# A change to a kernel

A Trainium2 kernel in raw Bass. Each change is traced through the code before it is run; then its result is given, and at the end why.

## The inputs

From the reference program:

~~~python
kernel_name = 'mk_seq_postln_d1_jaxref_r4_6d01df'
~~~

The reference program's inputs, by name, type and shape:

~~~text
L0_attn_x: float32 [16, 512, 256]
L0_attn_Wq: float32 [256, 256]
L0_attn_bq: float32 [256]
L0_attn_Wk: float32 [256, 256]
L0_attn_bk: float32 [256]
L0_attn_Wv: float32 [256, 256]
L0_attn_bv: float32 [256]
L0_attn_Wo: float32 [256, 256]
L0_attn_bo: float32 [256]
L0_ffn_wqkv: float32 [2, 256, 1536]
L0_ffn_q_scale: float32 [2, 64]
L0_ffn_k_scale: float32 [2, 64]
L0_ffn_wo: float32 [2, 512, 256]
L0_ffn_ln_g: float32 [2, 256]
L0_ffn_ln_b: float32 [2, 256]
L0_ffn_w1: float32 [2, 256, 1364]
L0_ffn_b1: float32 [2, 1364]
L0_ffn_w2: float32 [2, 682, 256]
L0_ffn_b2: float32 [2, 256]
~~~

## The kernel

This version passes the check below. Parts that the changes do not touch are left out, as marked.

~~~python
from contextlib import ExitStack
import numpy as np
import concourse.bass as bass
from concourse import mybir
F32 = mybir.dt.float32
F32R = mybir.dt.float32r
BF16 = mybir.dt.bfloat16
ACT = mybir.ActivationFunctionType
ALU = mybir.AluOpType
AX = mybir.AxisListType
P = 128
SEQS, SEQ, CH = 16, 512, 256
TILES = SEQ // P
CT = CH // P
HEADS, HDIM = 16, 16
JH = HEADS // CT
UNITS = TILES * TILES
EPS = 1e-5
TERMS = [(0, 0), (0, 1), (1, 0), (1, 1), (0, 2), (2, 0), (1, 2), (2, 1)]
def need(engine, sem, value):
    if not (isinstance(value, int) and value <= 0):
        engine.wait_ge(sem, value)
def lagged(n, u, lag, steps):
    return (n, 0, u - lag) if u >= lag else (n - 1, 1, u - lag + steps)
def exists(n):
    return not isinstance(n, int) or 0 <= n < SEQS
def less_at_of(ready_at, u):
    return [(i, 1) for i in range(4) if u == ready_at[i] + 2] + [(i, 0) for i in range(4) if u == ready_at[i] + 1]
def head_attention(nc, ctx, x_in, w, x_out, consts, W0=None, raw=None):
    ident, identr, half = consts["ident"], consts["identr"], consts["minus_half"]
    minus_identb = consts["minus_identb"]
    def sb(name, shape, dtype=F32):
        return ctx.enter_context(nc.sbuf_tensor("a_" + name, shape, dtype))
    def sem(name):
        return ctx.enter_context(nc.semaphore("a_" + name))
    def bank(name, shape=(P, 512)):
# ... lines 37 to 44 stand in the diff
    xT = sb("xT", [P, CT, SEQ])
    parts = [sb(f"parts{i}", [P, 3, CT, SEQ], BF16) for i in range(2)]
    qk8 = [[sb(f"{n}8{i}", [P, JH, CT, SEQ], BF16) for n in "qk"] for i in range(2)]
    v_pad = [sb(f"v{i}", [P, TILES, HEADS // 2, 64]) for i in range(2)]
    NE = 4
    probs = [sb(f"p{i}", [P, HEADS, P]) for i in range(NE)]
# ... lines 51 to 57 stand in the diff
    stats, carrier, mv = sb("stats", [P, 6]), sb("carrier", [P, 1]), [sb(f"mv{i}", [P, 2]) for i in range(2)]
    vareps, rstd, shift = ([sb(f"{n}{i}", [P, 1]) for i in range(2)] for n in ("ve", "rs", "sh"))
    normed = [sb(f"n{i}", [P, CH]) for i in range(2)]
    S = bank("S", (P, HEADS, P))
    O = bank("O", (P, CT + 1, P))
# ... lines 63 to 69 stand in the diff
    s_x = sem("x_loaded")
    s_xr = [sem(f"x_rows_loaded{i}") for i in range(2)]
    s_bo = sem("bias_terms")
    s_bor = sem("bias_rows")
    s_pz = sem("vpad_zeroed")
    s_pt = sem("proj_psum")
# ... lines 76 to 78 left out
    s_vv = sem("v_evacuated")
    s_pack = [[sem(f"packed_{n}{i}") for n in "qk"] for i in range(2)]
    s_S = sem("scores")
    s_hm = sem("half_max")
    s_nm = sem("negmax")
# ... lines 84 to 87 left out
    s_lz = sem("ln_z")
# ... lines 89 to 92 left out
    s_av = sem("av")
    s_oT = sem("oT")
    s_Y = sem("Y")
# ... lines 96 to 102 left out
    T_AT, V_AT, V_OUT_AT = 0, (12, 13, 14, 14), (14, 15)
    QK_AT = ((1, 2), (4, 5), (6, 8), (9, 10))
    READY_AT = tuple(at[1] for at in QK_AT)
    PARTS = 3
    DVE_HEADS = 12
    PACK_AT = tuple(u + 2 for u in READY_AT)
    X_AT = 2
    LAST_LAG = 9
# ... lines 111 to 121 stand in the diff
    def less_count(n, i, part):
        return 8 * n + LESS.index((i, part)) + 1
    def parts_at(u):
        first = [(i, part) for i in range(4) if u == READY_AT[i] + 1 for part in range(2)]
        last = [(i, 2) for i in range(4) if u == READY_AT[i] + 2]
        return first[:1] + last + first[1:]
    def part_count_order():
        order = [(i, part) for u in range(UNITS) for i, part in parts_at(u)]
        return order
    ORDER = part_count_order()
    LESS = [(i, part) for u in range(UNITS) for i, part in less_at_of(READY_AT, u)]
    def units_of(n):
        return range(UNITS if exists(n) else LAST_LAG + 1)
    @block.sync
    def _(sp):
# ... lines 137 to 143 left out
        def pack(n, par, i):
            which, ot = divmod(i, CT)
            sp.wait_ge(s_part, part_count(n, i, 2))
            for t, (of_k, of_q) in enumerate(TERMS):
                part = of_k if which else of_q
                sp.dma_start(qk8[par][which][16 * t:16 * t + 16, :, ot], parts[which][:, part, ot]
                             ).then_inc(s_pack[par][which], 16)
        for dst, name in ((wq, "Wq"), (wk, "Wk"), (wv, "Wv"), (wo, "Wo")):
# ... lines 152 to 163 stand in the diff
        sp.wait_ge(s_pt, CT)
        load_x(1)
        for i in range(4):
            pack(0, 0, i)
        def one(n, par, r):
            for u in units_of(n):
                if u == X_AT and exists(n) and exists(n + 2):
                    sp.wait_ge(s_pt, 8 * (n + 1) + CT)
                    load_x(n + 2)
                if u % TILES == TILES - 1 and exists(n):
                    load_rows(n, u // TILES)
                if u in PACK_AT and exists(n) and exists(n + 1):
                    pack(n + 1, 1 - par, PACK_AT.index(u))
                nn, back, uu = lagged(n, u, 9, UNITS)
                if uu % TILES == TILES - 1 and exists(nn):
                    qt = uu // TILES
                    sp.wait_ge(s_n, TILES * nn + qt + 1)
                    sp.dma_start(x_out[bass.ts(nn, 1), qt * P:(qt + 1) * P, :].rearrange("a p c -> p (a c)"),
                                 normed[qt % 2][:]).then_inc(s_out[qt % 2], 16)
        sequences(sp, one)
        for i in range(2):
            sp.wait_ge(s_out[i], 16 * SEQS * TILES // 2)
# ... lines 186 to 188 left out
    def _(pool):
        def sum_heads(n, u):
            U = UNITS * n + u
            e = probs[u % NE]
            need(pool, s_zt, 2 * U)
            pool.wait_ge(s_exp, 4 * U + 4)
            nc.gpsimd.tensor_tensor(z8[:], e[:, 0:8], e[:, 8:16], ALU.add).then_inc(s_zt, 1)
            pool.wait_ge(s_zt, 2 * U + 1)
            need(pool, s_z, U - 3)
            nc.gpsimd.tensor_tensor(z4[u % 4][:], z8[:, 0:4], z8[:, 4:8], ALU.add).then_inc(s_zt, 1)
        def normalise(n, u):
            e = probs[u % NE][:, DVE_HEADS:]
            pool.wait_ge(s_zi, UNITS * n + u + 1)
            nc.gpsimd.tensor_tensor(e, e, zinv[u % 2][:].unsqueeze(1).to_broadcast([P, HEADS - DVE_HEADS, P]),
                                    ALU.mult).then_inc(s_pp, 1)
        def rstd_of(n, qt):
# ... lines 205 to 207 left out
            nc.gpsimd.tensor_tensor(rstd[qt % 2][:], vareps[qt % 2][:], half[:, 0:1], ALU.pow).then_inc(s_rs, 1)
        nc.gpsimd.memset(ones_b[:], 1.0).then_inc(s_pz, 1)
        for i in range(2):
            nc.gpsimd.memset(v_pad[i][:], 0.0).then_inc(s_pz, 1)
        def one(n, par, r):
            for u in units_of(n):
                nn, back, uu = lagged(n, u, 3, UNITS)
                if exists(nn):
                    normalise(nn, uu)
                if exists(n):
                    sum_heads(n, u)
                nn, back, uu = lagged(n, u, 7, UNITS)
                if uu % TILES == TILES - 1 and exists(nn):
                    rstd_of(nn, uu // TILES)
        sequences(pool, one)
    @block.scalar
    def _(act):
        def evacuate_xT(n):
# ... lines 226 to 231 stand in the diff
                act.wait_ge(s_pt, 8 * n + 3 + i)
            else:
                act.wait_ge(s_less, less_count(n, i, part - 1))
            nc.scalar.activation(parts[which][:, part, ot], B[ot][:], ACT.Identity,
                                 bias=(bq, bk)[which][:, ot:ot + 1]).then_inc(s_part, 1)
        def ln_of_z(n, u):
            U = UNITS * n + u
            act.wait_ge(s_z, U + 1)
            need(act, s_zp, U)
            nc.scalar.activation(ln_z[:], Z, ACT.Ln, scale=1.0 / Z_SCALE).then_inc(s_lz, 1)
            act.wait_ge(s_lz, U + 1)
            need(act, s_pp, U - 1)
            nc.scalar.activation(zinv[u % 2][:], ln_z[:], ACT.Exp, scale=-1.0).then_inc(s_zi, 1)
        def zinv_to_psum(n, u):
            U = UNITS * n + u
            need(act, s_av, U)
            nc.scalar.activation(ZI, ln_z[:], ACT.Exp, scale=-1.0).then_inc(s_zp, 1)
        nc.scalar.preload_act_table_set("natural_log_exp_and_others")
        act.wait_ge(s_w, 16 * 8)
# ... lines 251 to 256 stand in the diff
            need(act, s_out[qt % 2], 16 * (2 * nn + qt // 2))
            nc.scalar.activation(normed[qt % 2][:], resid[qt % 2][:], ACT.Identity, bias=shift[qt % 2][:, 0:1],
                                 scale=rstd[qt % 2][:, 0:1]).then_inc(s_n, 1)
        def one(n, par, r):
            for u in units_of(n):
                if exists(n):
                    U = UNITS * n + u
                    need(act, s_av, U - NE + 1)
                    for b in range(4):
                        hs = slice(4 * b, 4 * b + 4)
                        act.wait_ge(s_sub, 4 * U + b + 1)
                        nc.scalar.activation(probs[u % NE][:, hs], S[:, hs], ACT.Exp, scale=HDIM ** -0.5).then_inc(s_exp, 1)
                nn, back, uu = lagged(n, u, 2, UNITS)
                if exists(nn):
                    ln_of_z(nn, uu)
                parts_now = parts_at(u) if exists(n) and exists(n + 1) else []
                if exists(n) and exists(n + 1) and u == T_AT + 1:
                    evacuate_xT(n + 1)
                for i, part in parts_now[:-1]:
                    part_of_qk(n + 1, i, part)
                nn, back, uu = lagged(n, u, 3, UNITS)
                if uu % TILES == TILES - 1 and exists(nn):
                    qt = uu // TILES
                    act.wait_ge(s_av, UNITS * nn + uu + 1)
                    need(act, s_Y, TILES * nn + qt - 1)
                    nc.scalar.activation(oT[qt % 2][:], O[:, 0:CT], ACT.Copy, scale=1.0 / Z_SCALE).then_inc(s_oT, 1)
                nn, back, uu = lagged(n, u, 2, UNITS)
                if exists(nn):
                    zinv_to_psum(nn, uu)
                for i, part in parts_now[-1:]:
                    part_of_qk(n + 1, i, part)
# ... lines 288 to 337 stand in the diff
                if residual_now:
                    qt = ur // TILES
                    dve.wait_ge(s_Y, TILES * nr + qt + 1)
                    dve.wait_ge(s_xr[qt % 2], 16 * (2 * nr + qt // 2 + 1))
                    need(dve, s_n, TILES * nr + qt - 1)
                    nc.vector.tensor_tensor(resid[qt % 2][:], Y, x_res[qt % 2][:], ALU.add).then_inc(s_r, 1)
                if exists(nn):
                    dve.wait_ge(s_zp, UNITS * nn + uu + 1)
                    e = probs[uu % NE][:, :DVE_HEADS]
                    nc.vector.tensor_tensor(e, e, ZI.unsqueeze(1).to_broadcast([P, DVE_HEADS, P]),
                                            ALU.mult).then_inc(s_p, 1)
                nn, back, uu = lagged(n, u, 8, UNITS)
                if uu % TILES == TILES - 1 and exists(nn):
# ... lines 351 to 356 left out
                nn, back, uu = lagged(n, u, 7, UNITS)
                if uu % TILES == TILES - 1 and exists(nn):
# ... lines 359 to 362 left out
                    nc.vector.bn_aggr(mv[qt % 2][:], stats[:]).then_inc(s_st, 1)
                    dve.wait_ge(s_st, 3 * m + 2)
                    nc.vector.tensor_scalar(vareps[qt % 2][:], mv[qt % 2][:, 1:2], EPS, None, ALU.add).then_inc(s_st, 1)
                nn, back, uu = lagged(n, u, 6, UNITS)
                if uu % TILES == TILES - 1 and exists(nn):
# ... lines 368 to 375 stand in the diff
        def piece_free(n, piece):
            if piece < 2:
                need(pe, s_vv, 2 * n - 1 + piece)
            elif piece < 4:
                pe.wait_ge(s_xT, 2 * n + piece - 1)
            else:
                pe.wait_ge(s_part, part_count(n, piece - 4, PARTS - 1))
        def transpose_x(n):
            for ct in range(CT):
                piece_free(n, ct)
                for t in range(TILES):
                    last = nc.tensor.transpose(B[ct][:, t * P:(t + 1) * P], x_tok[:, t, ct * P:(ct + 1) * P], ident[:])
                last.then_inc(s_pt, 1)
        def project_qk(n, i, k):
# ... lines 390 to 394 left out
            last = nc.tensor.matmul(B[ot][:], (wq, wk)[which][:, k, ot * P:(ot + 1) * P], xT[:, k],
                                    start=(k == 0), stop=(k == CT - 1), skip_group_check=True)
            if k == CT - 1:
                last.then_inc(s_pt, 1)
        def less_part(n, i, part):
            which, ot = divmod(i, CT)
            pe.wait_ge(s_part, part_count(n, i, part))
            nc.tensor.matmul(B[ot][:], minus_identb[:], parts[which][:, part, ot], start=False, stop=True,
                             skip_group_check=True).then_inc(s_less, 1)
        def project_v(n, tile, k):
# ... lines 405 to 419 stand in the diff
            last.then_inc(s_Y, 1)
        def scores_bank(n, par, r, u, b):
            U = UNITS * n + u
            if u == 0 and b == 0:
                for of in s_pack[par]:
                    pe.wait_ge(of, PACKED * (r + 1))
            qt, kt = u // TILES, u % TILES
            q8, k8 = qk8[par]
            need(pe, s_exp, 4 * U - 3 + b)
            for h in range(4 * b, 4 * b + 4):
                last = nc.tensor.matmul(S[:, h], k8[:, h % JH, h // JH, kt * P:(kt + 1) * P],
                                        q8[:, h % JH, h // JH, qt * P:(qt + 1) * P],
                                        start=(h % 4 == 0), stop=(h % 4 == 3))
            if b % 2 == 1:
                last.then_inc(s_S, 1)
        def less_max(U, u):
            pe.wait_ge(s_nm, U + 1)
            for b in range(4):
                nc.tensor.matmul(S[:, 4 * b:4 * b + 4], identr[:],
                                 negmax[u % 2][:].unsqueeze(1).to_broadcast([P, 4, P]),
                                 start=False, stop=True, skip_group_check=True).then_inc(s_sub, 1)
        def times_v(nn, uu, pn, part):
            qt, kt = uu // TILES, uu % TILES
            t, e = divmod(part, 2)
            if part == 0:
                if kt == 0:
                    need(pe, s_oT, TILES * nn + qt)
                pe.wait_ge(s_p, UNITS * nn + uu + 1)
                if uu == 0:
                    pe.wait_ge(s_vv, 2 * nn + 2)
            if part == 2 * (DVE_HEADS // JH):
                pe.wait_ge(s_pp, UNITS * nn + uu + 1)
            for g in range(4):
                last = nc.tensor.matmul(
                    O[32 * g:32 * g + 32, t], v_pad[pn][:, kt, 4 * t + g, 32 * e:32 * e + 32],
                    probs[uu % NE][:, JH * t + 2 * g + e], start=(kt == 0 and t == 0 and e == 0),
                    stop=(kt == TILES - 1 and e == 1 and t == 1), tile_position=(0, 32 * g),
                    skip_group_check=True)
            if part == 3:
                last.then_inc(s_av, 1)
        def sum_z(nn, uu, pair):
            U = UNITS * nn + uu
            if pair == 0:
                need(pe, s_lz, U)
                pe.wait_ge(s_zt, 2 * U + 2)
            for j in (2 * pair, 2 * pair + 1):
                last = nc.tensor.matmul(Z, ident[:], z4[uu % 4][:, j], start=(j == 0), stop=(j == 3),
                                        skip_group_check=True)
            if pair == 1:
                last.then_inc(s_z, 1)
        pe.wait_ge(s_w, 16 * 8)
        pe.wait_ge(s_x, 16)
        transpose_x(0)
        for i in range(4):
            for k in range(CT):
# ... lines 475 to 484 stand in the diff
            for u in units_of(n):
                ahead = exists(n) and exists(n + 1)
                if exists(n):
                    less_max(UNITS * n + u, u)
                nn, _, uu = lagged(n, u, 2, UNITS)
                if exists(nn):
                    nr, _, ur = lagged(n, u, 5, UNITS)
# ... lines 492 to 508 stand in the diff
                        less_part(n + 1, i, part)
                nn, back, uu = lagged(n, u, 3, UNITS)
                if exists(nn):
                    for part in range(4):
                        times_v(nn, uu, par if not back else 1 - par, part)
# ... lines 514 to 519 stand in the diff
                        transpose_x(n + 1)
                    for i in range(4):
                        for k in range(CT):
                            if QK_AT[i][k] == u:
                                project_qk(n + 1, i, k)
                    for tile in range(TILES):
                        for k in range(CT):
                            if V_AT[tile] == u:
                                project_v(n + 1, tile, k)
        sequences(pe, one)
def make_constants(nc, ctx):
    def sb(name, shape, dtype=F32):
        return ctx.enter_context(nc.sbuf_tensor("c_" + name, shape, dtype))
    c = {"ident": sb("ident", [P, P]), "identr": sb("identr", [P, P], F32R),
         "identb": sb("identb", [P, P], BF16), "minus_identb": sb("minus_identb", [P, P], BF16),
         "minus_half": sb("half", [P, 16])}
    s_i = ctx.enter_context(nc.semaphore("c_identity"))
    with nc.Block() as block:
        @block.gpsimd
        def _(pool):
# ... lines 540 to 545 left out
        def _(dve):
# ... lines 547 to 552 left out
LAYERS = 2
LHEADS, LDIM = 8, 64
INNER = LHEADS * LDIM
HID = int(CH * 4 * 2 / 3)
# ... lines 557 to 559 left out
ALL_SEQS = LAYERS * SEQS
ALL_TILES = ALL_SEQS * TILES
# ... lines 562 to 564 left out
def layer_of(n):
    return n // SEQS
def load_layer(nc, ctx, tag):
    def sb(name, shape, dtype=F32):
        return ctx.enter_context(nc.sbuf_tensor(f"w{tag}_" + name, shape, dtype))
    return {"o": sb("o", [P, IH, CH]), "w2": sb("w2", [P, CHUNKS, CH]),
# ... lines 571 to 573 left out
def load_raw(engine, stage, w, j, sem):
    name, layer = SPLITS[j]
    src = w[name][layer].rearrange("(k p) o -> p k o", p=P)
    engine.dma_start(stage[:, :, 0:src.shape[-1]], src).then_inc(sem, 16)
def start_layer_loads(engine, dst, w, layer, sem):
    full = (CHUNKS - 1) * HC
    def load(out, src):
        engine.dma_start(out, src).then_inc(sem, 16)
# ... lines 582 to 588 left out
def layers(nc, ctx, x_a, x_b, y_out, w, W, raw, consts):
    ident, half, identb = consts["ident"], consts["minus_half"], consts["identb"]
    def sb(name, shape, dtype=F32):
        return ctx.enter_context(nc.sbuf_tensor("b_" + name, shape, dtype))
# ... lines 593 to 596 left out
    x_tok = [sb(f"x{i}", [P, TILES, CH]) for i in range(2)]
    x2 = [sb(f"x2{i}", [P, TILES, CH]) for i in range(2)]
# ... lines 599 to 639 left out
    x0 = [sb(f"x0{i}", [P, 2, CH]) for i in range(2)]
# ... lines 641 to 643 left out
    X = [bank(f"X{i}") for i in range(3)]
    SB = bank("S", (P, 4, 2 * P))
    M = bank("M")
    F = [bank(f"F{i}", (P, 2, 2 * P)) for i in range(2)]
    s_w = sem("weights")
# ... lines 649 to 674 left out
    s_S = sem("scores")
# ... lines 676 to 709 left out
    def split_at(n, w_):
        return {(0, 2): 1, (SEQS - 1, 2): 2, (SEQS, 3): 3}.get((n, w_)) if isinstance(n, int) else None
# ... lines 712 to 716 left out
    def gated(engine, unit, n, w_, t):
        h, _, m = output_half(n, w_)
# ... lines 719 to 721 left out
        engine.wait_ge(s_ge, 2 * m + h + 1)
        engine.wait_ge(s_Fa, 3 * (TILES * m + 2 * h + 2))
        unit.tensor_tensor(a_sb[h][0:HC, 0:CHUNKS - 1, cols], a_sb[h][0:HC, 0:CHUNKS - 1, cols],
                           g_sb[h][0:HC, 0:CHUNKS - 1, cols], ALU.mult)
        unit.tensor_tensor(a_sb[h][0:LAST, CHUNKS - 1, cols], a_sb[h][0:LAST, CHUNKS - 1, cols],
                           g_sb[h][0:LAST, CHUNKS - 1, cols], ALU.mult).then_inc(s_um[t], 1)
    def tile_exists(t):
        return not isinstance(t, int) or 0 <= t < ALL_TILES
# ... lines 730 to 745 stand in the diff
    def _(sp):
        def load_x(n, par, r, layer):
            src = x_a if layer == 0 else x_b
            s = n - layer * SEQS
            sp.dma_start(x_tok[par][:], src[bass.ts(s, 1), :, :].rearrange("a (t p) c -> p (a t) c", p=P)
                         ).then_inc(s_x[par], 16)
        start_layer_loads(sp, W[1], w, 1, s_w)
        sp.dma_start(base_tab[:], w["tab"].rearrange("(t p) k d -> p t k d", p=P)).then_inc(s_w, 16)
        H = LDIM // 2
        for layer in range(LAYERS):
            for i, name in enumerate(("q_scale", "k_scale")):
                row = w[name][layer]
                sp.dma_start(srow[layer][:, 2 * i], row.partition_broadcast(P)).then_inc(s_w, 16)
                swapped = w[name + "_swapped"][layer]
                sp.dma_start(srow[layer][:, 2 * i + 1], swapped.partition_broadcast(P)).then_inc(s_w, 16)
        load_x(0, 0, 0, 0)
        def one(n, par, r, layer):
            for w_ in range(TILES):
                T = TILES * n + w_
                j = {(0, 0): 1, (0, 3): 2, (SEQS - 1, 3): 3}.get((n, w_)) if isinstance(n, int) else None
                if j is not None:
                    sp.wait_ge(s_split, j)
                    load_raw(sp, raw, w, j, s_raw)
                n1, w1 = back(n, w_, 1)
                if tile_exists(T - 1):
                    p1 = par if w_ >= 1 else 1 - par
                    sp.wait_ge(s_x2, T)
                    src = x2[p1][:, w1, P:CH]
                    for lo, hi in ((0, 112), (112, 127)):
                        sp.dma_start(hs[lo + 1:hi + 1, w1], src[lo:hi]).then_inc(s_sh[w1], 16)
                    if w1 < TILES - 1:
                        sp.dma_start(hs[0:1, w1 + 1], src[127:128]).then_inc(s_sh[w1], 16)
                if w_ % 2 == 0:
                    h, d, m = finished_half(n, w_)
                    if seq_exists(m):
                        if layer(-d) == LAYERS - 1:
                            sp.wait_ge(s_y, 2 * (m - SEQS) + h + 1)
                            dst, src, s = y_out, y[h], m - SEQS
                        else:
                            sp.wait_ge(s_xo, 4 * m + 2 * h + 2)
                            dst, src, s = x_b, xo[h], m
                        sp.dma_start(dst[bass.ts(s, 1), h * 2 * P:(h + 1) * 2 * P, :].rearrange("a (t p) c -> p (a t) c", p=P),
                                     src[:]).then_inc(s_stored[h], 16)
                if w_ == (2 if isinstance(n, int) and n == SEQS + 1 else 1) and seq_exists(n + 1) and seq_exists(n):
                    need(sp, s_x2, TILES * n)
                    if isinstance(n, int) and SEQS <= n + 1 <= SEQS + 2:
                        for h in range(2):
                            sp.wait_ge(s_stored[h], 16 * (n - SEQS + 2 if n + 1 < SEQS + 2 else SEQS))
                    load_x(n + 1, 1 - par, None, layer(1))
                if w_ % 2 == 1:
                    h, d, m = output_half(n, w_)
                    if seq_exists(m) and layer(-d) == LAYERS - 1:
                        sp.wait_ge(s_stored[h], 16 * m)
                        sp.dma_start(x0[h][:], x_a[bass.ts(m - SEQS, 1), h * 2 * P:(h + 1) * 2 * P, :]
                                     .rearrange("a (t p) c -> p (a t) c", p=P)).then_inc(s_x0[h], 16)
                if isinstance(n, int) and n == ALL_SEQS + 1 and w_ == 2:
                    break
        sequences(sp, one)
        for h in range(2):
            sp.wait_ge(s_stored[h], 16 * ALL_SEQS)
    @block.gpsimd
    def _(pool):
        def rotate(t):
            pool.wait_ge(s_rot, 2 * t + 1)
            nc.gpsimd.tensor_tensor(t1[0][:], t1[0][:], t2[0][:], ALU.add).then_inc(s_qr, 1)
            pool.wait_ge(s_rot, 2 * t + 2)
            nc.gpsimd.tensor_tensor(t1[1][:], t1[1][:], t2[1][:], ALU.add).then_inc(s_ks, 1)
        def spread_inverses(t):
            pool.wait_ge(s_ri, t + 1)
            need(pool, s_R, t)
            nc.gpsimd.tensor_tensor(sq[:, 1], rinv[:].unsqueeze(2).to_broadcast([P, LHEADS, LDIM]),
                                    one_col[:].unsqueeze(2).to_broadcast([P, LHEADS, LDIM]), ALU.mult).then_inc(s_rw, 1)
        def norms(t, p):
# ... lines 819 to 823 left out
            nc.gpsimd.tensor_tensor(newton[:], newton[:], three_halves[:], ALU.add).then_inc(s_nw, 1)
# ... lines 825 to 843 left out
        def one(n, par, r, layer):
            for w_ in range(TILES):
                T = TILES * n + w_
                if tile_exists(T - 1):
                    spread_inverses(T - 1)
                if tile_exists(T - 2):
                    slot = (w_ - 2) % TILES
                    cols = slice(slot * P, (slot + 1) * P)
                    pool.wait_ge(s_hne, T - 1)
                    nc.gpsimd.tensor_tensor(hnT[:, LOW, :, cols], hnT32[:], hnT[:, HIGH, :, cols], ALU.subtract
                                            ).then_inc(s_hnl, 1)
                if tile_exists(T + 1):
                    rotate(T + 1)
                if tile_exists(T + 1):
                    norms(T + 1, (w_ + 1) % 2)
                if w_ % 2 == 0:
                    h, d, m = finished_half(n, w_)
                    if seq_exists(m) and layer(-d) == LAYERS - 1:
                        j = 2 * (m - SEQS) + h
                        pool.wait_ge(s_fs, 6 * j + 6)
                        nc.gpsimd.tensor_tensor(frstd[:, :, 0], fve[:, :, 0], half[:, 0:2], ALU.pow).then_inc(s_fr, 1)
                if tile_exists(T - 1):
                    p = (w_ + 1) % 2
                    pool.wait_ge(s_st, 4 * (T - 1) + 4)
                    need(pool, s_hn, T - 2)
                    nc.gpsimd.tensor_tensor(rstd[p][:, 0:1], ve[p][:, 0:1], half[:, 0:1], ALU.pow).then_inc(s_rs, 1)
                if w_ % 2 == 0:
                    gated(pool, nc.gpsimd, n, w_, 1)
                if isinstance(n, int) and n == ALL_SEQS + 1 and w_ == 2:
                    break
        sequences(pool, one)
    @block.scalar
    def _(act):
        def evacuate_hT(T, w_):
            act.wait_ge(s_hT, T + 2)
            if tile_exists(T + 1):
# ... lines 880 to 883 left out
                nc.scalar.activation(hT1[1 - p][:, HIGH, 0:1], last_col, ACT.Copy).then_inc(s_hTe, 1)
        def evacuate_hnT(T, n, w_, layer):
# ... lines 886 to 888 left out
            if tile_exists(T - 2):
# ... lines 890 to 892 left out
                for ct in range(CT):
                    for dst in (hnT[:, HIGH, ct, w2_ * P:(w2_ + 1) * P], hnT32[:, ct]):
                        last = nc.scalar.activation(dst, X[2][:, (2 + ct) * P:(3 + ct) * P], ACT.Identity,
                                                    bias=W2["ln_b"][:, ct:ct + 1], scale=W2["ln_g"][:, ct:ct + 1])
# ... lines 897 to 903 left out
        def squares(t):
            act.wait_ge(s_q, t + 1)
            need(act, s_ss, 2 * t - 1)
            nc.scalar.activation(sq[:, 0], X[0][:], ACT.Square).then_inc(s_sq, 1)
            act.wait_ge(s_k, t + 1)
            nc.scalar.activation(sq[:, 1], X[1][:], ACT.Square).then_inc(s_sq, 1)
# ... lines 910 to 915 left out
        def evacuate_v(t, w_):
            act.wait_ge(s_v, t + 1)
            need(act, s_AV, t - 2)
            nc.scalar.activation(v[:, w_], X[2][:], ACT.Copy).then_inc(s_ve, 1)
        def gate(T, i, w_, layer):
# ... lines 921 to 923 left out
            nc.scalar.activation(g_sb[w_ // 2][0:rows, c], F[i % 2][0:rows, 1], ACT.Identity,
                                 bias=W[layer(-1)]["b1"][0:rows, 1, c:c + 1]).then_inc(s_Fg, 1)
        def split_high(j):
            need(act, s_raw, 16 * j)
            if j == 2:
                act.wait_ge(s_v, TILES * SEQS)
            if j == 3:
                act.wait_ge(s_F, 3 * TILES * SEQS)
            src, high, _ = split_weights(j)
            nc.scalar.activation(high, src, ACT.Copy).then_inc(s_high, 1)
        split_high(0)
        act.wait_ge(s_w, WEIGHTS)
# ... lines 936 to 941 left out
        def one(n, par, r, layer):
            for w_ in range(TILES):
# ... lines 944 to 948 left out
                if live:
                    act.wait_ge(s_qkT, 2 * T + 1)
                    nc.scalar.activation(qT[:, HIGH], X[0][:].rearrange("p (b q) -> p b q", q=P), ACT.Copy).then_inc(s_qkTe, 1)
# ... lines 952 to 958 left out
                if tile_exists(T - 1):
                    act.wait_ge(s_AV, T)
                    nc.scalar.activation(oU[:], M[:].rearrange("p (b q) -> p b q", q=P), ACT.Copy).then_inc(s_oU, 1)
# ... lines 962 to 999 left out
        def exps(T, w_, hf):
            act.wait_ge(s_nb, 2 * T + hf + 1)
            for e in range(2):
                for ps in range(2):
                    i, h = 2 * e + ps, 4 * hf + 2 * ps + e
                    last = nc.scalar.activation(probs[hf][:, i, keys(w_)], SB[:, i, keys(w_)], ACT.Exp,
                                                bias=nb[hf][:, i:i + 1], scale=rn[w_ % 2][:, h:h + 1],
                                                accum_out=rs[w_ % 2][:, h:h + 1])
            last.then_inc(s_pr, 1)
        def evacuate_PT(w_, hf):
            nc.scalar.activation(PT[hf][:, :, keys(w_)], SB[:, :, keys(w_)], ACT.Copy).then_inc(s_PTe, 1)
        sequences(act, one)
    @block.vector
    def _(dve):
        def rot_products(t, w_, layer):
            for i in range(2):
                dve.wait_ge(s_sq, 2 * t + i + 1)
                need(dve, s_qkT, 2 * t - 1 + i)
                src = X[i][:].rearrange("p (h d) -> p h d", d=LDIM)
# ... lines 1019 to 1031 left out
        def scale_k(t, p):
            dve.wait_ge(s_rn, t + 1)
            nc.vector.tensor_tensor(t1[1][:], t1[1][:], rn[p][:, LHEADS:2 * LHEADS].unsqueeze(2)
                                    .to_broadcast([P, LHEADS, LDIM]), ALU.mult).then_inc(s_kr, 1)
# ... lines 1036 to 1040 left out
        def row_max(T, w_, hf):
            cols = slice(0, P) if w_ == 0 else slice(0, 2 * P)
            dve.wait_ge(s_S, 2 * T + hf + 1)
            nc.vector.tensor_reduce(out=mx[:], in_=SB[:, :, cols], axis=AX.X, op=ALU.max).then_inc(s_mx, 1)
# ... lines 1045 to 1049 left out
        def value(T, i, w_, layer):
# ... lines 1051 to 1053 left out
            nc.vector.tensor_scalar(a_sb[w_ // 2][0:rows, c], F[i % 2][0:rows, 0],
                                    W[layer(-1)]["b1"][0:rows, 0, c:c + 1], None, ALU.add).then_inc(s_Fa, 1)
        def split_low(j):
            dve.wait_ge(s_high, j + 1)
            src, high, low = split_weights(j)
            nc.vector.tensor_tensor(low, src, high, ALU.subtract).then_inc(s_split, 1)
# ... lines 1060 to 1070 left out
        dve.wait_ge(s_w, WEIGHTS)
        for layer in range(LAYERS):
# ... lines 1073 to 1078 left out
        def one(n, par, r, layer):
            for w_ in range(TILES):
# ... lines 1081 to 1106 left out
                if tile_exists(T - 1):
# ... lines 1108 to 1110 left out
                    nc.vector.tensor_tensor(x2[p1][:, w1_], M[:, 0:CH], x_tok[p1][:, w1_], ALU.add).then_inc(s_x2, 1)
# ... lines 1112 to 1127 left out
                if tile_exists(T - 1):
# ... lines 1129 to 1139 left out
                    nc.vector.tensor_scalar(ve[q][:, 0:1], mv[q][:, 1:2], EPS, None, ALU.add).then_inc(s_st, 1)
                h, d, m = output_half(n, w_)
                if seq_exists(m):
# ... lines 1143 to 1146 left out
                    nc.vector.tensor_tensor(xo[h][:, t], F[1][:, t], x2[pm][:, 2 * h + t], ALU.add).then_inc(s_xo, 1)
# ... lines 1148 to 1154 left out
        def final_stats(m, h):
            j = 2 * (m - SEQS) + h
            dve.wait_ge(s_xo, 4 * m + 2 * h + 2)
            dve.wait_ge(s_x0[h], 16 * (m - SEQS + 1))
            nc.vector.tensor_tensor(xo[h][:], xo[h][:], x0[h][:], ALU.add).then_inc(s_fs, 1)
# ... lines 1160 to 1167 left out
            nc.vector.tensor_scalar(fve[:, :, 0], fmv[:, :, 1], EPS, None, ALU.add).then_inc(s_fs, 1)
# ... lines 1169 to 1177 left out
    def _(pe):
# ... lines 1179 to 1201 left out
        def projection_ready(t, layer):
            pe.wait_ge(s_hTl, t + 1)
            if isinstance(t, int) and t % (TILES * SEQS) == 0:
                pe.wait_ge(s_split, SPLITS.index(("wqkv", layer)) + 1)
# ... lines 1206 to 1217 left out
        def scores(T, w_, hf):
# ... lines 1219 to 1221 left out
            for e in range(2):
                nc.tensor.matmul(SB[:, 2 * e:2 * e + 2, cols], identb[:],
                                 m.unsqueeze(1).to_broadcast([P, 2, cols.stop]), start=True, stop=False,
                                 skip_group_check=True)
# ... lines 1226 to 1234 left out
            last.then_inc(s_S, 1)
# ... lines 1236 to 1256 left out
        def hidden(T, i, w_, layer):
            f = 3 * (T - TILES) + i
            c, hf = 3 * (w_ % 2) + i, w_ // 2
            if i == 0:
                if w_ % 2 == 0:
                    pe.wait_ge(s_hnl, T - 2)
                if isinstance(T, int) and T % (TILES * SEQS) == TILES:
                    pe.wait_ge(s_split, SPLITS.index(("w1", layer(-1))) + 1)
# ... lines 1265 to 1280 left out
        pe.wait_ge(s_w, WEIGHTS)
# ... lines 1282 to 1288 left out
        def one(n, par, r, layer):
# ... lines 1290 to 1371 left out
def build(nc, w, y_out):
    x_a = nc.dram_tensor("x_after_heads", (SEQS, SEQ, CH), F32).ap()
    x_b = nc.dram_tensor("x_after_layer", (SEQS, SEQ, CH), F32).ap()
# ... lines 1375 to 1414 left out
~~~

## The check

Each version is built for the chip and then run in the instruction-level simulator with its race detector on. The run must end, and the outputs must be finite and agree with the reference within bounds. A version can fail by a data race, a semaphore race, a deadlock, NaN or inf, wrong values, a read of memory that it has not written, or a refusal by the build. The simulator fills memory that was never written with NaN and refuses most reads of bytes that still belong to an earlier tile.

## Change 1, to the kernel above

~~~diff
--- before.py
+++ after.py
@@ -37,8 +37,9 @@
         return ctx.enter_context(nc.psum_tensor("a_" + name, list(shape), F32))
     wq, wk, wv, wo = (sb(n, [P, CT, CH]) for n in ("wq", "wk", "wv", "wo"))
     bq, bk = (sb(n, [P, CT]) for n in ("bq", "bk"))
-    bv_rows, bo_row = sb("bv", [P, CH]), sb("bo", [1, CH])
-    bo_terms, bo_rest, bo_rows = sb("bo_t", [1, 3, CH], BF16), sb("bo_r", [1, 2, CH]), sb("bo_b", [3, CH], BF16)
+    OUT, VALUE = 0, 1
+    b_row, b_rest = sb("b_row", [1, 2, CH]), sb("b_rest", [1, 2, 2, CH])
+    b_terms, b_rows = sb("b_terms", [1, 3, 2, CH], BF16), sb("b_rows", [3, 2, CH], BF16)
     ones_b = sb("ones_b", [3, P], BF16)
     x_tok = sb("x", [P, TILES, CH])
     x_res = [sb(f"xr{i}", [P, CH]) for i in range(2)]
@@ -51,7 +52,7 @@
     z8, z4 = sb("z8", [P, 8, P]), [sb(f"z4{i}", [P, 4, P]) for i in range(4)]
     zinv = [sb(f"zi{i}", [P, P]) for i in range(2)]
     negmax = [sb(f"nm{i}", [P, P], F32R) for i in range(2)]
-    low_max = sb("low_max", [P, P])
+    half_max = sb("half_max", [P, 2, P])
     ln_z = sb("ln_z", [P, P])
     oT = [sb(f"oT{i}", [P, CT, P]) for i in range(2)]
     resid = [sb(f"r{i}", [P, CH]) for i in range(2)]
@@ -63,7 +64,7 @@
     ZI = O[:, CT]
     YZ = bank("YZ", (P, 2, CH))
     Y = YZ[:, 0]
-    Z, HM = YZ[:, 1, :P], YZ[:, 1, P:]
+    Z = YZ[:, 1, :P]
     B = [bank("B0"), bank("B1")]
     s_w = sem("weights_loaded")
     s_w0 = sem("next_weights_loaded")
@@ -111,11 +112,7 @@
     Z_SCALE = 4.0
     block = ctx.enter_context(nc.Block())
     def sequences(engine, one):
-        one(0, 0, 0)
-        with engine.Fori(0, (SEQS - 4) // 2) as i:
-            one(2 * i + 1, 1, i)
-            one(2 * i + 2, 0, i + 1)
-        for n in range(SEQS - 3, SEQS + 1):
+        for n in range(SEQS + 1):
             one(n, n % 2, n // 2)
     def part_count(n, i, part):
         return PARTS * 4 * n + ORDER.index((i, part)) + 1
@@ -152,12 +149,12 @@
             sp.dma_start(dst[:], w[name].rearrange("(k p) o -> p k o", p=P)).then_inc(s_w, 16)
         sp.dma_start(bq[:], w["bq"]).then_inc(s_w, 16)
         sp.dma_start(bk[:], w["bk"]).then_inc(s_w, 16)
-        sp.dma_start(bv_rows[:], w["bv"].partition_broadcast(P)).then_inc(s_w, 16)
-        sp.dma_start(bo_row[:], w["bo"].unsqueeze(0)).then_inc(s_w, 16)
+        sp.dma_start(b_row[:, OUT], w["bo"].unsqueeze(0)).then_inc(s_w, 16)
+        sp.dma_start(b_row[:, VALUE], w["bv"].unsqueeze(0)).then_inc(s_w, 16)
         load_x(0)
         sp.wait_ge(s_bo, 5)
         for t in range(3):
-            sp.dma_start(bo_rows[t:t + 1], bo_terms[0:1, t]).then_inc(s_bor, 16)
+            sp.dma_start(b_rows[t:t + 1], b_terms[0:1, t]).then_inc(s_bor, 16)
         if W0 is not None:
             start_layer_loads(sp, W0, w, 0, s_w0)
             load_raw(sp, raw, w, 0, s_w0)
@@ -226,6 +223,14 @@
             for ct in range(CT):
                 act.wait_ge(s_pt, 8 * n + ct + 1)
                 nc.scalar.activation(xT[:, ct], B[ct][:], ACT.Copy).then_inc(s_xT, 1)
+        def evacuate_v(n, par, j):
+            need(act, s_av, UNITS * (n - 1))
+            act.wait_ge(s_pt, 8 * n + 7 + j)
+            src = B[j][:].rearrange("p (t h e d) -> p t h e d", t=2, e=2, d=HDIM)
+            for e in range(2):
+                last = nc.scalar.activation(v_pad[par][:, 2 * j:2 * j + 2, :, 48 * e:48 * e + HDIM], src[:, :, :, e],
+                                            ACT.Copy)
+            last.then_inc(s_vv, 1)
         def part_of_qk(n, i, part):
             which, ot = divmod(i, CT)
             if part == 0:
@@ -251,6 +256,9 @@
         evacuate_xT(0)
         for i, part in ORDER:
             part_of_qk(0, i, part)
+        act.wait_ge(s_pz, 3)
+        for j in range(2):
+            evacuate_v(0, 0, j)
         def normalise_rows(nn, qt):
             m = TILES * nn + qt
             act.wait_ge(s_sh, m + 1)
@@ -288,50 +296,32 @@
                 nn, back, uu = lagged(n, u, 9, UNITS)
                 if uu % TILES == TILES - 1 and exists(nn):
                     normalise_rows(nn, uu // TILES)
+                if u in V_OUT_AT and exists(n) and exists(n + 1):
+                    evacuate_v(n + 1, 1 - par, V_OUT_AT.index(u))
         sequences(act, one)
     @block.vector
     def _(dve):
-        def evacuate_v(n, par, j):
-            need(dve, s_av, UNITS * (n - 1))
-            dve.wait_ge(s_pt, 8 * n + 7 + j)
-            src = B[j][:].rearrange("p (t h e d) -> p t h e d", t=2, e=2, d=HDIM)
-            bias = bv_rows[:].rearrange("p (h e d) -> p h e d", e=2, d=HDIM)
-            for e in range(2):
-                last = nc.vector.tensor_tensor(
-                    v_pad[par][:, 2 * j:2 * j + 2, :, 48 * e:48 * e + HDIM], src[:, :, :, e],
-                    bias[:, :, e].unsqueeze(1).to_broadcast([P, 2, HEADS // 2, HDIM]), ALU.add)
-            last.then_inc(s_vv, 1)
         dve.wait_ge(s_w, 16 * 8)
-        rest = [bo_row[0:1], bo_rest[0:1, 0], bo_rest[0:1, 1]]
+        rest = [b_row[0:1], b_rest[0:1, 0], b_rest[0:1, 1]]
         for t in range(3):
             if t:
                 dve.wait_ge(s_bo, 2 * t - 1)
-                nc.vector.tensor_tensor(rest[t], rest[t - 1], bo_terms[0:1, t - 1], ALU.subtract).then_inc(s_bo, 1)
+                nc.vector.tensor_tensor(rest[t], rest[t - 1], b_terms[0:1, t - 1], ALU.subtract).then_inc(s_bo, 1)
                 dve.wait_ge(s_bo, 2 * t)
-            nc.vector.tensor_copy(bo_terms[0:1, t], rest[t]).then_inc(s_bo, 1)
-        dve.wait_ge(s_pz, 3)
-        evacuate_v(0, 0, 0)
-        evacuate_v(0, 0, 1)
+            nc.vector.tensor_copy(b_terms[0:1, t], rest[t]).then_inc(s_bo, 1)
         def one(n, par, r):
             for u in units_of(n):
                 if exists(n):
                     U = UNITS * n + u
                     dve.wait_ge(s_S, 2 * U + 1)
                     need(dve, s_nm, U)
-                    nc.vector.tensor_reduce(out=low_max[:], in_=S[:, 0:8].rearrange("p h q -> p q h"),
-                                            axis=AX.X, op=ALU.max, negate=True).then_inc(s_hm, 1)
-                    nz, _, uz = lagged(n, u, 3, UNITS)
-                    if exists(nz):
-                        dve.wait_ge(s_lz, UNITS * nz + uz + 1)
-                    ny, _, uy = lagged(n, u, 5, UNITS)
-                    if uy % TILES == TILES - 1 and exists(ny):
-                        dve.wait_ge(s_Y, TILES * ny + uy // TILES + 1)
-                    dve.wait_ge(s_S, 2 * U + 2)
-                    nc.vector.tensor_reduce(out=HM, in_=S[:, 8:16].rearrange("p h q -> p q h"),
-                                            axis=AX.X, op=ALU.max, negate=True).then_inc(s_hm, 1)
+                    for half in range(2):
+                        dve.wait_ge(s_S, 2 * U + half + 1)
+                        nc.vector.tensor_reduce(out=half_max[:, half], in_=S[:, 8 * half:8 * half + 8].rearrange("p h q -> p q h"),
+                                                axis=AX.X, op=ALU.max, negate=True).then_inc(s_hm, 1)
                     dve.wait_ge(s_hm, 2 * U + 2)
                     need(dve, s_sub, 4 * U - 4)
-                    nc.vector.tensor_tensor(negmax[u % 2][:], low_max[:], HM, ALU.min).then_inc(s_nm, 1)
+                    nc.vector.tensor_tensor(negmax[u % 2][:], half_max[:, 0], half_max[:, 1], ALU.min).then_inc(s_nm, 1)
                 nn, back, uu = lagged(n, u, 3, UNITS)
                 nr, _, ur = lagged(n, u, 5, UNITS)
                 residual_now = ur % TILES == TILES - 1 and exists(nr)
@@ -368,8 +358,6 @@
                     m = TILES * nn + uu // TILES
                     dve.wait_ge(s_r, m + 1)
                     nc.vector.bn_stats(stats[:], resid[uu // TILES % 2][:]).then_inc(s_st, 1)
-                if u in V_OUT_AT and exists(n) and exists(n + 1):
-                    evacuate_v(n + 1, 1 - par, V_OUT_AT.index(u))
         sequences(dve, one)
     @block.tensor
     def _(pe):
@@ -405,15 +393,18 @@
             j, t = divmod(tile, 2)
             if t == 0 and k == 0:
                 piece_free(n, 6 + j)
+                nc.tensor.matmul(B[j][:].rearrange("p (t c) -> p t c", t=2), ones_b[:],
+                                 b_rows[:, VALUE].unsqueeze(1).to_broadcast([3, 2, CH]), start=True, stop=False,
+                                 skip_group_check=True)
             last = nc.tensor.matmul(B[j][:, t * CH:(t + 1) * CH], xT[:, k, tile * P:(tile + 1) * P], wv[:, k],
-                                    start=(k == 0), stop=(k == CT - 1), skip_group_check=True)
+                                    start=False, stop=(k == CT - 1), skip_group_check=True)
             if t == 1 and k == CT - 1:
                 last.then_inc(s_pt, 1)
         def output(n, uu):
             qt = uu // TILES
             m = TILES * n + qt
             pe.wait_ge(s_oT, m + 1)
-            nc.tensor.matmul(Y, ones_b[:], bo_rows[:], start=True, stop=False, skip_group_check=True)
+            nc.tensor.matmul(Y, ones_b[:], b_rows[:, OUT], start=True, stop=False, skip_group_check=True)
             for k in range(CT):
                 last = nc.tensor.matmul(Y, oT[qt % 2][:, k], wo[:, k], start=False, stop=(k == CT - 1),
                                         skip_group_check=True)
@@ -475,10 +466,10 @@
                 project_qk(0, i, k)
             for part in range(PARTS - 1):
                 less_part(0, i, part)
+        pe.wait_ge(s_bor, 16 * 3)
         for tile in range(TILES):
             for k in range(CT):
                 project_v(0, tile, k)
-        pe.wait_ge(s_bor, 16 * 3)
         for b in range(4):
             scores_bank(0, 0, 0, 0, b)
         def one(n, par, r):
@@ -492,17 +483,12 @@
                     if ur % TILES == TILES - 1 and exists(nr):
                         pe.wait_ge(s_r, TILES * nr + ur // TILES + 1)
                 for b in range(4):
-                    if exists(nn) and b in (1, 2):
-                        sum_z(nn, uu, b - 1)
+                    if exists(nn) and b in (0, 2):
+                        sum_z(nn, uu, b // 2)
                     if exists(n) and u < UNITS - 1:
                         scores_bank(n, par, r, u + 1, b)
                     elif ahead:
                         scores_bank(n + 1, 1 - par, r + par, 0, b)
-                nz, _, uz = lagged(n, u, 2, UNITS)
-                nn, _, uu = lagged(n, u, 4, UNITS)
-                if uu % TILES == TILES - 1 and exists(nn):
-                    pe.wait_ge(s_lz, UNITS * nz + uz + 1 if exists(nz) else UNITS * SEQS)
-                    output(nn, uu)
                 lesses = less_at_of(READY_AT, u) if ahead else []
                 for i, part in lesses:
                     if part == 1:
@@ -514,6 +500,11 @@
                 for i, part in lesses:
                     if part == 0:
                         less_part(n + 1, i, part)
+                nz, _, uz = lagged(n, u, 2, UNITS)
+                nn, _, uu = lagged(n, u, 4, UNITS)
+                if uu % TILES == TILES - 1 and exists(nn):
+                    pe.wait_ge(s_lz, UNITS * nz + uz + 1 if exists(nz) else UNITS * SEQS)
+                    output(nn, uu)
                 if ahead:
                     if u == T_AT:
                         pe.wait_ge(s_x, 16 * (n + 2))
@@ -730,16 +721,8 @@
     def seq_exists(n):
         return not isinstance(n, int) or 0 <= n < ALL_SEQS
     def sequences(engine, one):
-        def peeled(n):
+        for n in range(ALL_SEQS + 2):
             one(n, n % 2, n // 2, lambda d: (n + d) // SEQS)
-        for n in range(4):
-            peeled(n)
-        for layer, first, end in ((0, 4, SEQS - 2), (1, SEQS + 2, 2 * SEQS - 2)):
-            with engine.Fori(0, (end - first) // 2) as i:
-                for j in range(2):
-                    one(2 * i + (first + j), j, i + first // 2, lambda d: layer)
-            for n in range(end, end + 4):
-                peeled(n)
     def back(n, w, lag):
         return (n, w - lag) if w >= lag else (n - 1, w - lag + TILES)
     @block.sync
~~~

### Trace

1. Hunks in order.
   - Buffers: `bv`, `bo*` become `b_row`, `b_rest`, `b_terms`, `b_rows` with an OUT/VALUE axis. `low_max` becomes `half_max` [P,2,P], and `HM` in bank YZ goes.
   - `sequences` is unrolled over n = 0..16.
   - SP loads bo and bv into `b_row` and sends three term rows to `b_rows` under `s_bor`.
   - `evacuate_v` moves from DVE to ACT (banks B0/B1, `v_pad`, `s_vv`, `s_av`, `s_pz`).
   - DVE max goes to SBUF, with the waits on `s_lz` and `s_Y` removed.
   - PE: a bias matmul from `ones_b` and `b_rows` opens each V bank. The `s_bor` wait moves up. `sum_z` runs at b = 0, 2. `output` runs after `times_v`.
   - `layers`: `sequences` is unrolled over 34 trips.

2. Bias shapes. `b_row[0:1]` is [1,2,256], `b_rest[0:1,0]` is [1,2,256] and `b_terms[0:1,t]` is [1,2,256], so the subtraction and copy agree. The DMA `b_rows[t:t+1]` ← `b_terms[0:1, t]` is [1,2,256] on both sides. Increments of `s_bo` are 1 + 2 + 2 = 5, which matches `sp.wait_ge(s_bo, 5)`. `s_w` still gets 4 + 2 + 2 = 8 DMAs, matching `16 * 8`. Both rows of `b_row` are loaded before DVE passes that wait.

3. Space. The bias set goes from 1+1+1.5+2+0.5 = 6 KiB to 2+4+3+1 = 10 KiB, and `half_max` adds 0.5 KiB. `W0` and `raw` are partly in left-out lines, so no total can be formed.

4. Unrolling, attention. The old loop passed r = i for n = 2i+1 and r = i+1 for n = 2i+2; both equal n // 2. Parity is the same. The trips 0, 1..12, 13..16 become 0..16, so semaphore targets keep their values.

5. Unrolling, layers. The old `layer` was the constant 0 on n = 4..13 and 1 on n = 18..29. `(n + d) // SEQS` gives the same there: 18 - 2 = 16 gives 1 and 13 + 1 = 14 gives 0. The lambda is used inside the call, so late binding of n does no harm. The visible special cases on `isinstance(n, int)` name n of 0, 15, 16, 17, 33, all peeled before.

6. V matmul arithmetic. The bias matmul writes [128, 2, 256] = 512 fp32, one bank, with `start=True`. The Trainium skill (PSUM) states that this clears the bits of the bank and then sets those of the written columns; the four later matmuls with `start=False` then add. Operands are bf16 with 3 contraction rows and a zero-step middle dim, free size 512. Channel order (h e d) is the same in bv and in the columns of `wv`, as the old bias view shows. Values come out right.

7. B bank reuse. At n+1, tiles 0..3 run at u = 12, 13, 14, 14. The bias matmul follows `piece_free(n, 6 + j)`, which waits for `part_count(n, 2 + j, 2)`, the last ACT read of that bank. Ordered.

8. ACT `evacuate_v`. It runs at the end of u = 14 and 15, with s_pt targets 8(n+1)+7 and +8, reached at the end of PE units 13 and 14. PE units 13 and 14 need nothing that ACT does after those points, so no cycle. `need(act, s_av, UNITS * n)` covers the last read of that parity's `v_pad`. The zero fill is covered by `act.wait_ge(s_pz, 3)`. The out and source are [P,2,8,16] on both sides, fp32. `transpose_x` needs `s_vv` 2n-1+piece, which counts one per j as before.

9. Start-up order. Does ACT block before PE can proceed? ACT does `evacuate_xT(0)`, the ORDER parts, then `s_pz`, then `s_pt` 7. PE needs the parts, then `s_bor`, which needs DVE and SP. DVE now waits only for `s_w`. No cycle.

10. DVE max. For U: `need(dve, s_nm, U)` protects `half_max` against the previous `tensor_tensor`. The two reductions wait for s_S 2U+1 and 2U+2; `s_hm` 2U+2 precedes the min. `negmax` is protected by s_sub 4U-4. The local name `half` is bound only inside DVE's `one`; Pool's `half[:, 0:1]` keeps the outer constant.

11. YZ bank without the removed waits. DVE now touches YZ only in the residual add, after `s_Y`. The PE `sum_z` of that unit comes after `pe.wait_ge(s_r, ...)`. `output` waits for `s_lz` of the same unit's Z, so the ACT read of Z is finished before Y is written and hence before DVE reads Y. The next ACT read of Z follows that `sum_z`. At the tail, n = 16 and u = 3, the wait is UNITS * SEQS = 256, reached. `output` after `times_v` needs `s_oT` from the preceding unit. `sum_z` pairs are `b // 2` = 0, 1. No bank conflict.

12. New reader of `ones_b`. The only write printed is Pool's `nc.gpsimd.memset(ones_b[:], 1.0).then_inc(s_pz, 1)`. The first read is now `nc.tensor.matmul(B[j][:]..., ones_b[:], b_rows[:, VALUE]...)` in `project_v(0, 0, 0)`. Which wait on PE carries `s_pz` >= 1?
    - PE itself waits for s_w, s_x, then s_xT and s_part through `piece_free`, `less_part`, and `s_bor` 48. None is a Pool increment.
    - `s_bor` comes from SP DMAs after `s_bo` 5, from DVE, which starts at `s_w`. The former `dve.wait_ge(s_pz, 3)` came after those copies and is now deleted.
    - `s_part` comes from ACT, whose `act.wait_ge(s_pz, 3)` stands after all the ORDER parts. The piece-6 and piece-7 counts are met before that line.
    - Pool's `ones_b` memset is in the same block as the PE code, so an earlier block's end does not cover it.

13. Did the old order close it? The old first read was in `output(0, 3)`, after `s_oT`, hence after `s_av`, `times_v` and `s_vv`, which followed DVE's `s_pz` wait. The new first read comes before any `s_vv`. The first five lines of `project_qk` are left out, so a wait there cannot be read. The printed lines give no chain from Pool to this matmul. The architecture overview of the Trainium skill says engines run in parallel and order only through semaphores, so the Pool write and PE read are unordered. In time the memset, an early instruction, most likely ends first, so the values would be good; a race detector judges order.

14. Weighing. Everything else closes: bank reuse, YZ, counts, unrolling. One access remains open, at the very start and on every schedule: PE reads `ones_b` with no semaphore path from the Pool memset. Uninitialised reading is possible but improbable in timing. The forecast is a data race on `ones_b`.

Verdict before the run: it fails with a data race (chance of passing: 14 in 100).

### Result

The version failed with a data race.

~~~text
RaceCondition: Single-core race (core 0)
READ(a_ones_b) without proper synchronization with prior op WRITE(a_ones_b) which is Pool instruction #9, but this READ is only synchronized with Pool instructions through #8.
Prior Instruction I-967 :  PL Memset out=[dt.bfloat16@a_ones_b_set:[[128, 3], [1, 128]]] mode=Const constant=16256  update:S[a_vpad_zeroed]++1
Current Instruction I-12264 :  PE Matmult wait:S[a_part]>=9 out=[dt.float32@a_B0_set:[[512, 128], [1, 512]]] in=[dt.bfloat16@a_b_rows_set+256:[[512, 3], [0, 2], [1, 256]], dt.bfloat16@a_ones_b_set:[[128, 3], [1, 128]]] start_tensor_calc=True stop_tensor_calc=False tile_size=(32, 128) tile_position=(0, 0) 
~~~

## Trying a fix

Step 12 found this fault. Write `I-967` is Pool's `ones_b` memset, its instruction #9; read `I-12264`, the bias matmul into `a_B0`, is synchronized only through #8. PE needs its own wait on `s_pz` before `project_v(0, 0, 0)`; the wait for `s_bor` stays for the rows.

~~~diff
--- before.py
+++ after.py
@@ -467,4 +467,5 @@
             for part in range(PARTS - 1):
                 less_part(0, i, part)
+        pe.wait_ge(s_pz, 3)
         pe.wait_ge(s_bor, 16 * 3)
         for tile in range(TILES):
~~~

The wait puts all three Pool memsets before the first bias matmul and every later PE read of `ones_b`. Its count of 3 is the full total of `s_pz`, so no increment is left uncounted, and the memsets wait for nothing, so no cycle arises. No space is added. The remaining risk is a second fault behind the first, in the moved evacuation, bank YZ or the unrolled layers; steps 7 to 11 hold for the attention part. Chance of passing: 85 in 100.

The patched version passed the check.

The run confirms that the missing order on `ones_b` was the fault and that no second one trips the check; the patched version was not run on a chip. The patch cures the fault with more order than needed: `pe.wait_ge(s_pz, 3)` also holds PE for the two `v_pad` memsets, though this matmul needs only the first. The change is kept whole. No other printed place needs the same repair.

## Why change 1 failed

Engines run in parallel and order only through semaphores, as the Trainium skill's architecture overview states, so the first read of `ones_b` needs a semaphore path from its memset. Before the change that read was in `output`, behind `s_oT`, `s_av`, `times_v` and `s_vv`, which followed DVE's wait on `s_pz`.

On a chip. A chip has the same missing order; wrong data there is possible but, given how early the memset runs, unlikely (not run).

The trace in hindsight. The forecast was right. Step 12 decided it, by listing PE's waits before the first `project_v` and finding none raised by Pool; step 13 named the earlier protection. Recounted: `s_bo` reaches 5, `s_w` has 8 DMAs, the bias set goes from 6 to 10 KiB per partition, the tail wait is 256. Step 13 left the unprinted lines of `project_qk` open; the message settles that they hold no wait ordering PE after the memset. Step 3's space doubt is settled by the patched version, which builds and passes. The YZ order of step 11 is likewise accepted by the checker in the patched version.

To carry over. When a change gives a constant buffer an earlier first reader, or moves the one wait on its initialiser to another engine, trace a semaphore path from that write to the new first read.
